# A change to a kernel

A Trainium2 kernel in raw Bass. Each change is traced through the code before it is run; then its result is given, and at the end why.

## The inputs

From the reference program:

~~~python
kernel_name = 'mk_adj_preln_d1_adj_r2_cb8bfc'
_drawn_inputs = setup_inputs
def setup_inputs(seed: int=0):
    np.random.seed(seed)
    _w = jnp.asarray
    def _rec_inputs():
        import jax
        import jax.numpy as jnp
        _gk = jax.random.key(seed)
        x = -0.0002928 + 1 * jax.random.normal(jax.random.fold_in(_gk, 1), (4096, 256), jnp.float32)
        _a = jax.random.bernoulli(jax.random.fold_in(_gk, 2), 0.000976562, (4096, 4096))
        adj = _a.astype(jnp.int32)
        return (x, adj)
    x, adj = _rec_inputs()
    def _L0_gnn_setup():
        import jax, jax.numpy as jnp
        import numpy as np
        N_X, N_NEIGH, D_IN, D_HID, D_OUT = (4096, 4096, 256, 32, 128)
        NEG_BIG = -9000000000000000.0
        key = jax.random.key(seed)
        ks = jax.random.split(key, 16)
        s_in = 1.0 / np.sqrt(D_IN)
        s_hid = 1.0 / np.sqrt(D_HID)
        return {'x': jax.random.normal(ks[0], (N_X, D_IN), jnp.float32), 'neigh': jax.random.normal(ks[1], (N_NEIGH, D_IN), jnp.float32), 'adj': jax.random.randint(ks[2], (N_X, N_NEIGH), 0, 2, jnp.int32), 'Wx1': jax.random.uniform(ks[3], (D_IN, D_HID), jnp.float32, -s_in, s_in), 'bx1': jnp.zeros((D_HID,), jnp.float32), 'Wx2': jax.random.uniform(ks[4], (D_HID, D_HID), jnp.float32, -s_hid, s_hid), 'bx2': jnp.zeros((D_HID,), jnp.float32), 'Wn1': jax.random.uniform(ks[5], (D_IN, D_HID), jnp.float32, -s_in, s_in), 'bn1': jnp.zeros((D_HID,), jnp.float32), 'Wn2': jax.random.uniform(ks[6], (D_HID, D_HID), jnp.float32, -s_hid, s_hid), 'bn2': jnp.zeros((D_HID,), jnp.float32), 'Wv': jax.random.uniform(ks[7], (D_IN, D_OUT), jnp.float32, -s_in, s_in), 'bv': jnp.zeros((D_OUT,), jnp.float32), 'Wfx': jax.random.uniform(ks[8], (D_IN, D_OUT), jnp.float32, -s_in, s_in), 'bfx': jnp.zeros((D_OUT,), jnp.float32)}
    _L0_gnn_all = _L0_gnn_setup()
    _L0_gnn_in = {k: v for k, v in _L0_gnn_all.items() if k in ('neigh', 'Wx1', 'bx1', 'Wx2', 'bx2', 'Wn1', 'bn1', 'Wn2', 'bn2', 'Wv', 'bv', 'Wfx', 'bfx')}
    del _L0_gnn_all
    return {'x': x, 'adj': adj, 'L0_gnn_neigh': _L0_gnn_in['neigh'], 'L0_gnn_Wx1': _L0_gnn_in['Wx1'], 'L0_gnn_bx1': _L0_gnn_in['bx1'], 'L0_gnn_Wx2': _L0_gnn_in['Wx2'], 'L0_gnn_bx2': _L0_gnn_in['bx2'], 'L0_gnn_Wn1': _L0_gnn_in['Wn1'], 'L0_gnn_bn1': _L0_gnn_in['bn1'], 'L0_gnn_Wn2': _L0_gnn_in['Wn2'], 'L0_gnn_bn2': _L0_gnn_in['bn2'], 'L0_gnn_Wv': _L0_gnn_in['Wv'], 'L0_gnn_bv': _L0_gnn_in['bv'], 'L0_gnn_Wfx': _L0_gnn_in['Wfx'], 'L0_gnn_bfx': _L0_gnn_in['bfx']}
def setup_inputs(seed=0):
    import zlib
    import numpy as np
    out = dict(_drawn_inputs(seed))
    spreads = {'L0_gnn_bx1': (0.0, 2.0),
     'L0_gnn_bx2': (0.0, 0.585),
     'L0_gnn_bn1': (0.0, 2.0),
     'L0_gnn_bn2': (0.0, 2.0),
     'L0_gnn_bv': (0.0, 0.1),
     'L0_gnn_bfx': (0.0, 0.1)}
    factors = {'L0_gnn_Wx1': 8.0, 'L0_gnn_Wx2': 8.0, 'L0_gnn_Wn1': 8.0, 'L0_gnn_Wn2': 8.0}
    for name, (base, spread) in spreads.items():
        noise = np.random.default_rng([zlib.crc32(name.encode()), seed]).standard_normal(out[name].shape)
        drawn = base * np.exp(spread * noise) if base else spread * noise
        out[name] = jnp.asarray(drawn.astype(out[name].dtype))
    for name, factor in factors.items():
        out[name] = (out[name] * factor).astype(out[name].dtype)
    return out
~~~

## The kernel

This version passes the check below. Parts that the changes do not touch are left out, as marked.

~~~python
import concourse.bass as bass
from concourse import mybir
from contextlib import ExitStack
def preln_gnn(nc, x, adj, neighT, wide, hidden, out):
    f32, bf16, f16, i32, u32 = (mybir.dt.float32, mybir.dt.bfloat16, mybir.dt.float16, mybir.dt.int32,
                                mybir.dt.uint32)
    ALU = mybir.AluOpType
    ACT = mybir.ActivationFunctionType
    AX = mybir.AxisListType
    P = 128
    N, D = x.shape
    M = adj.shape[1]
    KD = D // P
    R = 4
    G = N // (P * R)
    NT = N // P
    GW = P * R
    H = hidden.shape[0]
    DO = D // 2
    TW = DO + H
    MC = M // P
    Q = M // 512
    BIG = float(2 ** 100)
    EPS = 1e-5
    CELL = 512
    NK = M // CELL
    SEG = 4
    NC = SEG * 8
    NCAND = 3 * NC
    RANKS = 16
    J = 3
    X = RANKS - J
    CH = 2
    E = R * CH
    EXPBITS = 0x7F800000
    ROWBASE = (127 + 9) * 512
    NONE = 8192
    PKX, PKS, PKR, PKQ = 0, X, X + 1, X + 2
    PKW = X + 2 + H
    assert N == M and KD == 2 and CELL * NK == M and NK == 8
    x_v = x.rearrange("(g p r) d -> g p r d", p=P, r=R)
    adj_v = adj.rearrange("(g p r) m -> g p r m", p=P, r=R)
    out_v = out.rearrange("(g p r) d -> g p r d", p=P, r=R)
    PARTS = [[(0, R // 2), (R // 2, R)]] * G
    ROOTS = [(0, 1), (1, 3), (3, 5), (5, 7), (7, 8)]
    ROOTS_BY = [next(n for n, (g0, g1) in enumerate(ROOTS) if g0 <= g < g1) + 1 for g in range(G)]
    PARTS_BY = [sum(len(PARTS[i]) for i in range(g + 1)) for g in range(G)]
    ctx = ExitStack()
    with ctx:
        def sb(name, shape, dt=f32):
            return ctx.enter_context(nc.sbuf_tensor(name, shape, dt))
        def sem(name):
            return ctx.enter_context(nc.semaphore(name))
        table = nc.dram_tensor("table", (M + 1, TW), f32).ap()
        tab_w = table[0:M].rearrange("(g p r) d -> g p r d", p=P, r=R)
        tab_r = table[0:M].rearrange("(c p) d -> p c d", p=P)
        ident = sb("ident", [P, P])
        identb = sb("identb", [P, P], bf16)
        bitdiag = sb("bitdiag", [P, NK, P], bf16)
        before = sb("before", [P, P], bf16)
        ones16 = sb("ones16", [1, P], f16)
        colcode = sb("colcode", [1, CELL], f16)
        onesf = sb("onesf", [P, P])
        onesrow = onesf[0:1, :]
        meanw = sb("meanw", [P, 1])
        colno = sb("colno", [P, CH * P], f16)
        rowno = sb("rowno", [P, P], f16)
        colid = sb("colid", [P, 1])
        negslot = sb("negslot", [P, CH, X])
        nowhere = sb("nowhere", [P, RANKS])
        unused = sb("unused", [P, RANKS])
        halfneg = sb("halfneg", [P, 2 * R])
        wide_all = sb("wide_all", [P, 2 * KD * TW + TW])
        wide_w = {s: wide_all[:, o:o + KD * TW].rearrange("p (k w) -> p k w", k=KD)
                  for s, o in (("n", 0), ("x", KD * TW + TW))}
        bias_n = wide_all[:, KD * TW:KD * TW + TW]
        bias_x = sb("bias_x", [P, TW])
        bias_rows = sb("bias_rows", [P, 2, TW], bf16)
        onesb = sb("onesb", [P, P], bf16)
        hid_w = sb("hid_w", [H, R * H + H + 2])
        w2xT = hid_w[:, 0:R * H]
# ... lines 82 to 88 left out
        vmean = sb("vmean", [1, TW])
        xall = sb("xall", [P, NT, D])
        stats = sb("stats", [P, R, 6])
        meanvar = sb("meanvar", [P, NT, 2])
        vareps = sb("vareps", [P, NT])
        rstd = sb("rstd", [P, NT])
        shift = sb("shift", [P, NT])
        tx = sb("tx", [P, R * H])
        txT = sb("txT", [R * H, P])
        pk = sb("pk", [P, NT, PKW + 1])
        NA = 3
        NB = 3
        adjt = [sb(f"adjt{b}", [P, M], i32) for b in range(NA)]
        bitsall = sb("bitsall", [P, NB, M], bf16)
        bits = [bitsall[:, b, :] for b in range(NB)]
        tab = [t.rearrange("p (r w) -> p r w", r=R) for t in
# ... lines 105 to 107 left out
               [taball[:, b].rearrange("p r w -> p (r w)") for b in range(2)]]
        adjsum = sb("adjsum", [P, NT])
        cand = sb("cand", [P, R, NCAND])
        cand2 = sb("cand2", [P, R, NCAND])
# ... lines 112 to 120 left out
        unmask = [sb(f"unmask{b}", [P, R, RANKS]) for b in range(2)]
        index = [sb(f"index{b}", [P, R, RANKS], u32) for b in range(2)]
        count = sb("count", [P, NT])
        extra = sb("extra", [P, R], bf16)
        ends = sb("ends", [P, NT])
        passed = sb("passed", [P, R, CH * P], f16)
        pick = [sb(f"pick{b}", [P, R, CH * P]) for b in range(2)]
# ... lines 128 to 137 left out
        NCB = 3
        colsall = sb("colsall", [P, NCB, R, J + CH, TW])
        cols = [colsall[:, b] for b in range(NCB)]
        staged = colsall[:].rearrange("p b r j w -> p (b r j w)")[:, 0:NT * D].rearrange("p (g k w) -> p g k w", g=G, k=KD)
        prod = wide_all[:, 0:R * J * H].rearrange("p (r j h) -> p r j h", r=R, j=J)
        prodx = sb("prodx", [P, E, H])
# ... lines 144 to 155 left out
        xprob = sb("xprob", [P, E])
        bad = sb("bad", [P, 2, NT])
        badsum = sb("badsum", [P, 1])
        flag = sb("flag", [1, 1], i32)
        spare = colsall[:].rearrange("p b r j w -> p (b r j w)")
        d_adjt = [adjt[b][:] for b in range(2)]
        L = adjt[2][:].bitcast(f32)
        naT = bitsall[:, 1:NB, :].rearrange("p b m -> p (b m)").bitcast(f32)[0:H + 1, :]
        masked = bits[0]
        V = spare[:, 0:MC * DO].rearrange("p (c d) -> p c d", d=DO)
        na = spare[:, MC * DO:MC * TW].rearrange("p (c h) -> p c h", h=H)
        negpart = [spare[:, MC * TW + 512 * k:MC * TW + 512 * (k + 1)] for k in range(2)]
        PT = [spare[:, MC * TW + 512 * (2 + k):MC * TW + 512 * (3 + k)] for k in range(2)]
        d_q = hgrp[:].rearrange("p r d -> p (r d)")[:, 0:R * (H + 1)].rearrange("p (r h) -> p r h", r=R)
        xag = rowsT[0][0:H + 1, 0, :]
        TAIL = MC * TW + 512 * 4
# ... lines 172 to 178 left out
        psS = [ctx.enter_context(nc.psum_tensor(f"psS{b}", [P, 512], f32)) for b in range(2)]
        psT2 = ctx.enter_context(nc.psum_tensor("psT2", [P, 1024], f32))
        psT = [psT2[:, 512 * k:512 * (k + 1)] for k in range(KD)]
        psW = ctx.enter_context(nc.psum_tensor("psW", [P, 1024], f32))
        psE = ctx.enter_context(nc.psum_tensor("psE", [P, 512], f32))
        psO = ctx.enter_context(nc.psum_tensor("psO", [P, 512], f32))
# ... lines 185 to 200 left out
        NNW, NXW = 1, 3
# ... lines 202 to 230 left out
        bias_ready = sem("bias_ready")
        adj_loaded = [sem(f"adj_loaded{b}") for b in range(NA)]
        adj_read = sem("adj_read")
        searched = sem("searched")
# ... lines 235 to 305 left out
        d_xpose = sem("d_xpose")
        d_pt = [sem(f"d_pt{k}") for k in range(2)]
        d_agg = sem("d_agg")
        d_rinv = sem("d_rinv")
        d_xres = sem("d_xres")
        d_right = sem("d_right")
        d_stored = sem("d_stored")
        pe_gate, dve_gate = sem("pe_gate"), sem("dve_gate")
        NPC = 11
        def tiles(g):
            return slice(R * g, R * (g + 1))
        def groups(g0, g1):
            return slice(R * g0, R * g1)
        def exists(g):
            return 0 <= g < G
        block = ctx.enter_context(nc.Block())
        @block.sync
        def _(sp):
            def load_adj(t):
                if t >= NA:
                    sp.wait_ge(adj_read, t - NA + 1)
                sp.dma_start(adjt[t % NA][:], adj_v[t // R, :, t % R, :]).then_inc(adj_loaded[t % NA], 16)
            def load_x(g):
                sp.dma_start(xall[:, tiles(g), :], x_v[g]).then_inc(x_loaded[g], 16)
            sp.dma_start(wide_all[:, 0:KD * TW + TW], wide[0:P, 0:KD * TW + TW]).then_inc(n_weights_loaded, 16)
            for j in range(1, G, 2):
                sp.dma_start(staged[:, j], neighT[j]).then_inc(n_loaded[j], 16)
            def store(g):
                sp.wait_ge(result_ready, g + 1)
                sp.dma_start(out_v[g], xall[:, tiles(g), :]).then_inc(out_stored, 16)
            load_x(0)
            load_adj(0)
            load_adj(1)
            sp.wait_ge(table_stored[5], 16)
            load_adj(2)
            load_x(1)
            load_adj(3)
            load_x(2)
            for t in range(NA + 1, NT):
                load_adj(t)
                if t in (R, R + 1):
                    load_x(t - 1)
                if t % R == 1 and t >= 2 * R and t // R + 3 < G:
                    load_x(t // R + 3)
                if t >= 17 and t % R == 1:
                    store((t - 17) // R)
            for g in range(R, G):
                store(g)
            sp.wait_ge(flag_ready, 1)
            incomplete = sp.value_load(flag[0:1, 0:1], min_val=0, max_val=1)
            with sp.If(incomplete != 0):
                sp.dma_start(V, tab_r[:, :, 0:DO]).then_inc(d_table, 16)
                sp.dma_start(na, tab_r[:, :, DO:TW]).then_inc(d_table, 16)
                for r in range(2):
                    sp.dma_start(d_adjt[r], adj_v[0, :, r, :]).then_inc(d_adj[r], 16)
                def dense_loads(g, last):
                    sp.wait_ge(d_right, R * g + 1)
                    sp.dma_start(xres, x_v[g, :, :, DO:D]).then_inc(d_xres, 16)
                    for r in range(2, R):
                        sp.wait_ge(d_mask, R * g + r - 1)
                        sp.dma_start(d_adjt[r % 2], adj_v[g, :, r, :]).then_inc(d_adj[r % 2], 16)
                    for r in range(0 if last else 2):
                        sp.wait_ge(d_mask, R * g + r + 3)
                        sp.dma_start(d_adjt[r], adj_v[g + 1, :, r, :]).then_inc(d_adj[r], 16)
                with sp.Fori(0, G - 1) as g:
                    dense_loads(g, False)
                dense_loads(G - 1, True)
            sp.wait_ge(out_stored, 16 * G)
        @block.gpsimd
        def _(pool):
            nfilled = [0]
            def fill(t, v):
                nc.gpsimd.memset(t, v).then_inc(filled, 1)
                nfilled[0] += 1
            def select(m, op, fill_, base, mult=1, step=-1, n=P):
                pool.wait_ge(filled, nfilled[0])
                nc.gpsimd.affine_select(out=m, in_=m, compare_op=op, fill=fill_, base=base,
                                        pattern=[[step, n]], channel_multiplier=mult).then_inc(filled, 1)
                nfilled[0] += 1
            def count_up(t, n, base, mult=0, step=1):
                nc.gpsimd.iota(t, pattern=[[step, n]], base=base, channel_multiplier=mult,
                               allow_small_or_imprecise_dtypes=True).then_inc(consts_ready, 1)
            def add_values(j):
                pool.wait_ge(tab_ready, j + 1)
                pool.wait_ge(vsum_added, j)
                nc.gpsimd.tensor_tensor(vsum, vsum, tab[j][:, :, 0:DO], ALU.add).then_inc(vsum_added, 1)
            def roots(n):
                g0, g1 = ROOTS[n]
                ts = groups(g0, g1)
                pool.wait_ge(var_ready, R * g1)
                nc.gpsimd.tensor_scalar(vareps[:, ts], meanvar[:, ts, 1], EPS, None, ALU.add).then_inc(vareps_ready, 1)
                pool.wait_ge(vareps_ready, n + 1)
                nc.gpsimd.tensor_tensor(rstd[:, ts], vareps[:, ts], halfneg[:, 0:R * (g1 - g0)], ALU.pow).then_inc(rstd_ready, 1)
            def gather(g):
                b = g % NCB
                def own(r):
                    for j in range(J):
                        nc.gpsimd.indirect_dma_start(cols[b][:, r, j, :], None, table[:, :],
                                                     bass.IndirectOffsetOnAxis(ap=index[g % 2][:, r, j:j + 1], axis=0),
                                                     bounds_check=bound, oob_is_err=False).then_inc(gathered[b], 16)
                def others():
                    pool.wait_ge(xindex_ready, g + 1)
                    for e in range(E):
                        if g == G - 1 and e == E - 2:
                            pool.sem_inc(last_rows, 1)
                        nc.gpsimd.indirect_dma_start(cols[b][:, e // CH, J + e % CH, :], None, table[:, :],
                                                     bass.IndirectOffsetOnAxis(ap=xindex[:, e:e + 1], axis=0),
                                                     bounds_check=bound, oob_is_err=False).then_inc(xgathered[b], 16)
                if g >= NCB:
                    pool.wait_ge(mixed, g - NCB + 1)
                for i, (r0, r1) in enumerate(PARTS[g]):
                    if i == 1 and g in (0, 1, 3, 5):
                        roots((0, 1, 3, 5).index(g) + 1)
                    pool.wait_ge(index_ready, PARTS_BY[g] - len(PARTS[g]) + i + 1)
                    for r in range(r0, r1):
                        own(r)
                others()
            fill(ident[:], 0.0)
            select(ident[:], ALU.not_equal, 1.0, 0)
            fill(vsum, 0.0)
            fill(identb[:], 0.0)
            fill(before[:], 1.0)
            fill(nowhere[:], float(2 ** 20))
            fill(unused[:], -BIG)
            select(identb[:], ALU.not_equal, 1.0, 0)
            select(before[:], ALU.is_ge, 0.0, -1, -1, 1)
            count_up(colcode[:], CELL, 0)
            count_up(colno[:], CH * P, 0)
            count_up(rowno[:], P, 1)
            count_up(colid[:], 1, 0, 1)
            nc.gpsimd.iota(negslot[:], pattern=[[P, CH], [-1, X]], base=0, channel_multiplier=0,
                           allow_small_or_imprecise_dtypes=True).then_inc(consts_ready, 1)
            pool.wait_ge(filled, nfilled[0])
            nc.gpsimd.memset(nowhere[:, 0:1], float(M + 257)).then_inc(consts_ready, 1)
            nc.gpsimd.memset(unused[:, 0:1], 0.0).then_inc(consts_ready, 1)
            nc.gpsimd.memset(halfneg[:], -0.5).then_inc(consts_ready, 1)
            nc.gpsimd.memset(vmean[:], 0.0).then_inc(consts_ready, 1)
            nc.gpsimd.memset(ones16[:], 1.0).then_inc(consts_ready, 1)
            nc.gpsimd.memset(spare[:, NT * D:], 0.0).then_inc(consts_ready, 1)
            nc.gpsimd.iota(pk[:, :, PKR:PKR + 1], pattern=[[0, NT]], base=-1, channel_multiplier=-1,
                           allow_small_or_imprecise_dtypes=True).then_inc(consts_ready, 1)
            for j in range(G):
                add_values(j)
                if j == 5:
                    roots(0)
            pool.wait_ge(vmean_copied, 1)
            nc.gpsimd.dma_start(table[M:M + 1, :], vmean[:]).then_inc(mean_stored, 16)
            for j in range(G):
                pool.wait_ge(table_stored[j], 16)
            pool.wait_ge(mean_stored, 16)
            pool.wait_ge(consts_ready, NPC + 1)
            pool.wait_ge(wide_made, G)
            bound = pool.to_reg(M)
# ... lines 459 to 461 left out
        def _(pe):
# ... lines 463 to 475 left out
            def wide_n(j):
                pe.wait_ge(n_loaded[j], 16)
                if j >= 2:
                    pe.wait_ge(tab_ready, j - 1)
                for r in range(R):
                    for k in range(KD):
                        o = 512 * (r // 2) + TW * (r % 2)
                        last = nc.tensor.matmul(psN[j % 2][:, o:o + TW], staged[:, j, k, r * P:(r + 1) * P],
                                                wide_w["n"][:, k, :], start=k == 0, stop=k == KD - 1)
                last.then_inc(wide_made, 1)
            def wide_x(g):
# ... lines 487 to 492 left out
                for r in range(R):
# ... lines 494 to 497 left out
                    for k in range(KD):
                        last = nc.tensor.matmul(psW[:, o:o + TW], rowsT[g % 2][:, k, r * P:(r + 1) * P],
                                                wide_w["x"][:, k, :], start=False, stop=r % 2 == 1 and k == KD - 1)
                last.then_inc(wide_made, 1)
            def turn_tx(g):
                pe.wait_ge(tanh_x, g + 1)
                nc.tensor.transpose(psTx, tx[:], ident[:]).then_inc(tx_turned, 1)
            def make_q(g):
                pe.wait_ge(txT_copied, g + 1)
                nc.tensor.matmul(psQ, onesrow, qb[:].rearrange("p r h -> p (r h)"), start=True, stop=False)
                nc.tensor.matmul(psQ, txT[:], qw[:].rearrange("p r h -> p (r h)"), start=False,
                                 stop=True).then_inc(q_made, 1)
            def prepare():
                nc.tensor.matmul(psPrep, w2xT, w2nT, start=True, stop=True).then_inc(qw_made, 1)
            def prepare_bias():
                pe.wait_ge(qw_ready, 1 + R)
                nc.tensor.matmul(psPrep[0:1, :], b2x, w2nT, start=True, stop=True).then_inc(qw_made, 1)
            def search(t):
                b, c = t % 2, t % NB
                pe.wait_ge(adj_read, t + 1)
                if t >= 2:
                    pe.wait_ge(cells_kept, SEG * (t - 1))
                nc.tensor.matmul(psS[b][:], ones16[:], colcode[:], start=True, stop=False)
                for k in range(NK):
                    last = nc.tensor.matmul(psS[b][:], bitdiag[:, k, :], bits[c][:, k * CELL:(k + 1) * CELL],
                                            start=False, stop=k == NK - 1)
                last.then_inc(searched, 1)
            def place_extra(g):
                pe.wait_ge(extra_ready, PARTS_BY[g])
                if g > 0:
                    pe.wait_ge(got_ready, g)
                else:
                    pe.wait_ge(vmean_copied, 1)
                    pe.wait_ge(qw_ready, 2 + R)
                nc.tensor.matmul(psStart, before[:], extra[:], start=True, stop=True).then_inc(start_made, 1)
            def pick_extra(g):
                pe.wait_ge(pick_ready, R * (g + 1))
                pe.wait_ge(start_copied, g + 1)
                pe.wait_ge(ends_ready, g + 1)
                pe.wait_ge(pkx_ready, PARTS_BY[g])
                pe.wait_ge(q_ready, g + 1)
                for e in range(E):
                    r, c = e // CH, e % CH
                    last = nc.tensor.matmul(psPick[:, e, :], pick[g % 2][:, r, c * P:(c + 1) * P], pk[:, R * g + r, 0:PKW],
                                            start=True, stop=True)
                last.then_inc(picked, 1)
            def spread_scores(g):
                pe.wait_ge(spread_ready, g + 1)
                pe.wait_ge(pickT_ready, g + 1)
                if g > 0:
                    pe.wait_ge(result_ready, g)
                for e in range(E):
                    last = nc.tensor.matmul(psSpread[:, e // CH, :], pickT[g % 2][:, e, :], spread[:, e, :],
                                            start=e % CH == 0, stop=e % CH == CH - 1)
                last.then_inc(spread_made, 1)
            def give_back(g):
                pe.wait_ge(pnorm_ready, g + 1)
                for e in range(E):
                    r, c = e // CH, e % CH
                    last = nc.tensor.matmul(psBack[:, e, :], pick[g % 2][:, r, c * P:(c + 1) * P], pnorm[:, r, J:RANKS],
                                            start=True, stop=True)
                last.then_inc(back_made, 1)
            def mix(g):
                b = g % NCB
                pe.wait_ge(xweighted, g + 1)
                pe.wait_ge(backx_ready, g + 1)
                for e in range(E):
                    r, c = e // CH, e % CH
                    last = nc.tensor.matmul(psMix[:, r, :], pickT[g % 2][:, e, :], cols[b][:, r, J + c, 0:DO],
                                            start=c == 0, stop=c == CH - 1)
                last.then_inc(mixed, 1)
            def check():
                pe.wait_ge(check_step, 6)
                nc.tensor.matmul(psCheck, onesf[:], badsum[:], start=True, stop=True).then_inc(check_sum, 1)
            def warm_up(n):
                pe.wait_ge(qw_ready, 2 + R)
                for k in range(n):
                    nc.tensor.matmul(psO[:], identb[:], bitdiag[:, 0:4, :].rearrange("p k w -> p (k w)"), start=True, stop=True)
            def keep_warm(n):
                pe.wait_ge(cells_kept, SEG * NT)
                for k in range(n):
                    nc.tensor.matmul(psS[0][:], bitdiag[:, k % NK, :], bits[(NT - 1) % NB][:, 0:CELL], start=True, stop=True)
            pe.wait_ge(n_weights_loaded, 16 * NNW)
            for j in range(G):
# ... lines 582 to 608 left out
            for i in range(-1, G):
                f = i + 2
                if i == G - 2:
                    keep_warm(8)
                if i >= 0 and exists(i + 1):
                    place_extra(i + 1)
                if i == G - 2:
                    keep_warm(7)
                if exists(f):
                    search(R * f + 1)
                if i >= 0 and exists(i + 1):
                    pick_extra(i + 1)
                if i == G - 1:
# ... lines 622 to 648 left out
            with pe.If(incomplete != 0):
# ... lines 650 to 658 left out
                with pe.Fori(0, G) as g:
# ... lines 660 to 665 left out
                    for r in range(R):
# ... lines 667 to 673 left out
                        def weights_T(u):
                            pe.wait_ge(d_pt[u % 2], (Q // 2) * t + u // 2 + 1)
                            for c in range(4):
                                last = nc.tensor.transpose(dbank[2 + u % 2][:, c * P:(c + 1) * P],
                                                           L[:, (4 * u + c) * P:(4 * u + c + 1) * P], ident[:])
                            last.then_inc(d_xpose, 1)
# ... lines 680 to 682 left out
                        for u in range(Q):
# ... lines 684 to 686 left out
                            for c in range(4):
                                last = nc.tensor.matmul(dbank[4][:, 0:DO], PT[u % 2][:, c * P:(c + 1) * P], V[:, 4 * u + c, :],
                                                        start=(u == 0 and c == 0), stop=(u == Q - 1 and c == 3))
                        last.then_inc(d_agg, 1)
        @block.scalar
        def _(act):
# ... lines 693 to 696 left out
            act.dma_start(bias_x[:], wide[P, 0:TW].partition_broadcast(P)).then_inc(x_weights_loaded, 16)
            def read_adj(t):
                act.wait_ge(adj_loaded[t % NA], 16 * (t // NA + 1))
                if t >= NB:
                    act.wait_ge(searched, t - NB + 1)
                if t == NB - 1:
                    act.wait_ge(vsum_added, 6)
                    for j in range(3, 6):
                        act.wait_ge(table_stored[j], 16)
                nc.scalar.activation(bits[t % NB], adjt[t % NA][:], ACT.Relu,
                                     accum_out=adjsum[:, t:t + 1]).then_inc(adj_read, 1)
            def copy_T(g):
                act.wait_ge(turned, g + 1)
                if g >= 2:
                    act.wait_ge(wide_made, G + g - 1)
                else:
                    act.wait_ge(vsum_added, g + 2)
                    act.wait_ge(table_stored[g + 1], 16)
                nc.scalar.activation(rowsT[g % 2][:].rearrange("p k w -> p (k w)"), psT2[:], ACT.Copy).then_inc(T_copied, 1)
            def tanh_rows(j):
                act.wait_ge(tab_ready, j + 1)
                nc.scalar.activation(tab[j][:, :, DO:TW], tab[j][:, :, DO:TW], ACT.Tanh).then_inc(tanh_n, 1)
                act.wait_ge(tanh_n, j + 1)
                act.dma_start(tab_w[j], tab[j]).then_inc(table_stored[j], 16)
            def normalise(g):
                act.wait_ge(shift_ready, g + 1)
                act.wait_ge(x_loaded[g], 16)
                if g > 0:
                    act.wait_ge(turned, g)
                else:
                    act.wait_ge(vsum_added, 1)
                    act.wait_ge(table_stored[0], 16)
                for r in range(R):
                    t = R * g + r
                    nc.scalar.activation(hgrp[:, r, :], xall[:, t, :], ACT.Relu, scale=rstd[:, t:t + 1],
                                         bias=shift[:, t:t + 1]).then_inc(h_ready, 1)
            def tanh_hid(g):
                act.wait_ge(left_ready, g + 1)
                if g > 0:
                    act.wait_ge(tx_turned, g)
                nc.scalar.activation(tx[:].rearrange("p (a c h) -> p a c h", a=2, c=2), psW_v[:, :, :, DO:TW],
                                     ACT.Tanh).then_inc(tanh_x, 1)
            def copy_txT(g):
                act.wait_ge(tx_turned, g + 1)
                if g > 0:
                    act.wait_ge(q_made, g)
                nc.scalar.activation(txT[:], psTx, ACT.Copy).then_inc(txT_copied, 1)
            def keep_picked(g):
                act.wait_ge(picked, g + 1)
                if g >= 2:
                    act.wait_ge(prodx_ready, g - 1)
                nc.scalar.activation(got[g % 2][:], psPick, ACT.Copy).then_inc(got_ready, 1)
            def extra_rows(g):
                b = g % 2
                act.wait_ge(got_ready, g + 1)
                if g >= 2:
                    act.wait_ge(mixed, g - 1)
                if g == 1:
                    for j in (6, 7):
                        act.wait_ge(table_stored[j], 16)
                for e in range(E):
                    nc.scalar.activation(pickT[b][:, e, :], rowno[:], ACT.Square, bias=got[b][:, e, PKR:PKR + 1]).then_inc(away_from, 1)
                act.wait_ge(away_from, E * (g + 1))
                nc.scalar.activation(pickT[b], pickT[b], ACT.Relu, bias=1.0, scale=-1.0).then_inc(pickT_ready, 1)
            def exponentials(g):
                act.wait_ge(shifted, g + 1)
                nc.scalar.activation(prob[:], masked_s[:], ACT.Exp).then_inc(exp_ready, 1)
            for j in range(G):
                tanh_rows(j)
                if j == 4:
                    read_adj(0)
            read_adj(1)
            normalise(0)
            copy_T(0)
            read_adj(2)
            tanh_hid(0)
            copy_txT(0)
            read_adj(3)
            read_adj(R)
            normalise(1)
            keep_picked(0)
            read_adj(R + 1)
            for i in range(-1, G):
                f = i + 2
                if exists(f):
                    copy_T(f)
                    read_adj(R * f + 2)
                if i >= 0 and exists(i + 1):
                    keep_picked(i + 1)
                if exists(i + 1):
                    extra_rows(i + 1)
                if exists(i):
                    exponentials(i)
                if exists(f):
                    read_adj(R * f + 3)
                if exists(f + 1):
                    normalise(f + 1)
                    read_adj(R * (f + 1))
                if exists(f):
                    tanh_hid(f)
                    copy_txT(f)
                if exists(f + 1):
                    read_adj(R * (f + 1) + 1)
            act.wait_ge(flag_ready, 1)
            incomplete = act.value_load(flag[0:1, 0:1], min_val=0, max_val=1)
            with act.If(incomplete != 0):
                act.wait_ge(result_ready, G)
                act.sem_inc(d_pt[0], 1)
                act.sem_inc(d_stored, 16)
                with act.Fori(0, G) as g:
                    act.wait_ge(d_qturned, g)
                    nc.scalar.activation(d_q, pk[:, bass.ds(g * R, R), PKQ:PKW + 1], ACT.Copy).then_inc(d_qcopied, 1)
                    act.wait_ge(d_qturned, g + 1)
                    act.wait_ge(d_right, R * g + 1)
                    nc.scalar.activation(xag, dbank[5][0:H + 1, :], ACT.Copy).then_inc(d_xag, 1)
                    for r in range(R):
                        t = R * g + r
                        for q in range(Q):
# ... lines 815 to 828 left out
        def _(dve):
            def table_rows(j):
                dve.wait_ge(wide_made, j + 1)
                if j == 0:
                    dve.wait_ge(n_weights_loaded, 16 * NNW)
                nc.vector.tensor_tensor(tab[j].rearrange("p (a c) w -> p a c w", a=2), psN_v[j % 2],
                                        bias_n.unsqueeze(1).unsqueeze(1).to_broadcast([P, 2, 2, TW]),
                                        ALU.add).then_inc(tab_ready, 1)
            def moments(g):
                dve.wait_ge(x_loaded[g], 16)
                if g > 0:
                    dve.wait_ge(var_ready, R * g)
                for r in range(R):
                    nc.vector.bn_stats(stats[:, r, :], xall[:, R * g + r, :]).then_inc(stats_ready, 1)
                dve.wait_ge(stats_ready, R * (g + 1))
                for r in range(R):
                    nc.vector.bn_aggr(meanvar[:, R * g + r, :], stats[:, r, :]).then_inc(var_ready, 1)
            def shifts(g):
                dve.wait_ge(rstd_ready, ROOTS_BY[g])
                dve.wait_ge(var_ready, R * (g + 1))
                nc.vector.scalar_tensor_tensor(shift[:, tiles(g)], meanvar[:, tiles(g), 0], -1.0, rstd[:, tiles(g)],
                                               ALU.mult, ALU.mult).then_inc(shift_ready, 1)
            def left_half(g):
                dve.wait_ge(wide_made, G + g + 1)
                dve.wait_ge(h_ready, R * (g + 1))
                xl = xall[:, tiles(g), 0:DO].rearrange("p (a c) w -> p a c w", a=2)
                nc.vector.tensor_tensor(xl, psW_v[:, :, :, 0:DO], xl, ALU.add).then_inc(left_ready, 1)
            def keep_q(g):
                dve.wait_ge(q_made, g + 1)
                nc.vector.tensor_copy(pk[:, tiles(g), PKQ:PKW + 1], psQ.rearrange("p (r h) -> p r h", r=R)).then_inc(q_ready, 1)
            def cells(t):
                g, r = t // R, t % R
                dve.wait_ge(searched, t + 1)
                if g > 0 and r == 0:
                    dve.wait_ge(replaced, R * g)
                for s in range(SEG):
                    w = CELL // SEG
                    nc.vector.max(cand[:, r, 8 * s:8 * s + 8], psS[t % 2][:, s * w:(s + 1) * w]).then_inc(cells_kept, 1)
            def rank(g, part):
                r0, r1 = PARTS[g][part]
                n, t0 = r1 - r0, R * g + r0
                q = PARTS_BY[g] - len(PARTS[g]) + part
                dve.wait_ge(cells_kept, SEG * (t0 + n))
                if q > 0:
                    dve.wait_ge(unmask_ready, q)
                for k in range(2):
                    have = cand[:, r0:r1, k * NC:(k + 1) * NC]
                    if k:
                        dve.wait_ge(rest_ready, 2 * q + k)
                    nc.vector.tensor_scalar(topbits[:, r0:r1], have.bitcast(i32), EXPBITS, None, ALU.bitwise_and).then_inc(bits_split, 1)
                    dve.wait_ge(bits_split, 2 * q + k + 1)
                    nc.vector.tensor_tensor(cand[:, r0:r1, (k + 1) * NC:(k + 2) * NC], have, topbits[:, r0:r1].bitcast(f32),
                                            ALU.subtract).then_inc(rest_ready, 1)
                dve.wait_ge(rest_ready, 2 * q + 2)
                for r in range(r0, r1):
                    nc.vector.max(code[:, r, 0:8], cand[:, r, :]).then_inc(ranked, 1)
                for r in range(r0, r1):
                    dve.wait_ge(ranked, 2 * t0 + r - r0 + 1)
                    nc.vector.match_replace(cand2[:, r, :], code[:, r, 0:8], cand[:, r, :], -1.0).then_inc(replaced, 1)
                for r in range(r0, r1):
                    dve.wait_ge(replaced, R * g + r + 1)
                    nc.vector.max(code[:, r, 8:16], cand2[:, r, :]).then_inc(ranked, 1)
            def decode(g, part):
# ... lines 892 to 918 left out
                dve.wait_ge(away_ready, q + 1)
                nc.vector.tensor_tensor(index[b][:, rs], place[:, rs], away[:, rs], ALU.add).then_inc(index_ready, 1)
                nc.vector.tensor_scalar(pk[:, ts, PKX:PKX + X], place[:, rs, J:RANKS], -1.0, float(NONE), ALU.mult,
                                        ALU.add).then_inc(pkx_ready, 1)
            def extra_places(g):
                b = g % 2
                dve.wait_ge(start_made, g + 1)
                nc.vector.tensor_copy(pk[:, tiles(g), PKS], psStart).then_inc(start_copied, 1)
                nc.vector.tensor_tensor(ends[:, tiles(g)], psStart, extra[:], ALU.add).then_inc(ends_ready, 1)
                dve.wait_ge(ends_ready, g + 1)
                if g > 0:
                    dve.wait_ge(pick_ready, R * g)
                for r in range(R):
                    nc.vector.tensor_scalar(passed[:, r, :], colno[:], ends[:, R * g + r:R * g + r + 1], None,
                                            ALU.is_ge).then_inc(passed_ready, 1)
                for r in range(R):
                    dve.wait_ge(passed_ready, R * g + r + 1)
                    nc.vector.scalar_tensor_tensor(pick[b][:, r, :], colno[:], pk[:, R * g + r, PKS:PKS + 1], passed[:, r, :],
                                                   ALU.is_ge, ALU.subtract).then_inc(pick_ready, 1)
# ... lines 938 to 952 left out
            def own_products(g):
                b = g % NCB
                dve.wait_ge(gathered[b], 16 * R * J * (g // NCB + 1))
                nc.vector.tensor_tensor(prod, cols[b][:, :, 0:J, DO:TW],
                                        pk[:, tiles(g), PKQ:PKW].unsqueeze(2).to_broadcast([P, R, J, H]),
                                        ALU.mult).then_inc(prod_ready, 1)
            def own_scores(g):
                b = g % NCB
                own_products(g)
                dve.wait_ge(xgathered[b], 16 * E * (g // NCB + 1))
                nc.vector.tensor_tensor(prodx[:].rearrange("p (r c) h -> p r c h", c=CH), cols[b][:, :, J:J + CH, DO:TW],
                                        got[g % 2][:, :, PKQ:PKW].rearrange("p (r c) h -> p r c h", c=CH),
                                        ALU.mult).then_inc(prodx_ready, 1)
                dve.wait_ge(prod_ready, g + 1)
                nc.vector.tensor_reduce(rawscore[:], prod, AX.X, ALU.add).then_inc(raw_ready, 1)
                dve.wait_ge(prodx_ready, g + 1)
                nc.vector.tensor_reduce(xscore[:], prodx[:], AX.X, ALU.add).then_inc(xscore_ready, 1)
                dve.wait_ge(xscore_ready, g + 1)
                nc.vector.tensor_tensor(spread[:], slot[g % 2][:], xscore[:].unsqueeze(2).to_broadcast([P, E, X]),
                                        ALU.mult).then_inc(spread_ready, 1)
                dve.wait_ge(raw_ready, g + 1)
                nc.vector.tensor_tensor(score[:, :, 0:J], rawscore[:], pk[:, tiles(g), PKW:PKW + 1].to_broadcast([P, R, J]),
                                        ALU.add).then_inc(score_ready, 1)
# ... lines 976 to 988 left out
            def softmax_out(g):
                dve.wait_ge(exp_ready, g + 1)
                nc.vector.tensor_reduce(zsum[:], prob[:], AX.X, ALU.add).then_inc(zsum_ready, 1)
                dve.wait_ge(zsum_ready, g + 1)
                nc.vector.reciprocal(zinv[:], zsum[:]).then_inc(zinv_ready, 1)
                dve.wait_ge(zinv_ready, g + 1)
                nc.vector.tensor_tensor(pnorm[:], prob[:], zinv[:].unsqueeze(2).to_broadcast([P, R, RANKS]),
                                        ALU.mult).then_inc(pnorm_ready, 1)
            def own_sum(g, js):
                b = g % NCB
                dve.wait_ge(pnorm_ready, g + 1)
                dve.wait_ge(h_ready, R * (g + 1))
                for j in js:
                    for r in range(R):
                        if j > 0:
                            dve.wait_ge(own_added, R * (J * g + j - 1) + r + 1)
                        xr = xall[:, R * g + r, DO:D]
                        nc.vector.scalar_tensor_tensor(xr, cols[b][:, r, j, 0:DO], pnorm[:, r, j:j + 1], xr,
                                                       ALU.mult, ALU.add).then_inc(own_added, 1)
            def weigh_extra(g):
                b = g % NCB
                dve.wait_ge(back_made, g + 1)
                nc.vector.tensor_tensor(backx[:], psBack, slot[g % 2][:], ALU.mult).then_inc(backx_ready, 1)
                dve.wait_ge(backx_ready, g + 1)
                nc.vector.tensor_reduce(xprob[:], backx[:], AX.X, ALU.add).then_inc(xprob_ready, 1)
                dve.wait_ge(xprob_ready, g + 1)
                theirs = cols[b][:, :, J:J + CH, 0:DO]
                nc.vector.tensor_tensor(theirs, theirs, xprob[:].rearrange("p (r c) -> p r c", c=CH).unsqueeze(3).to_broadcast([P, R, CH, DO]),
                                        ALU.mult).then_inc(xweighted, 1)
            def result(g):
                dve.wait_ge(mixed, g + 1)
                xr = xall[:, tiles(g), DO:D]
                dve.wait_ge(own_added, R * J * (g + 1))
                nc.vector.tensor_tensor(xr, psMix, xr, ALU.add).then_inc(result_ready, 1)
            def prepare():
                dve.wait_ge(qw_made, 1)
                dve.wait_ge(qw_ready, 1)
                for r in range(R):
                    nc.vector.tensor_copy(qw[r * H:(r + 1) * H, r, :], psPrep[r * H:(r + 1) * H, 0:H + 1]).then_inc(qw_ready, 1)
            def prepare_bias():
                dve.wait_ge(qw_made, 2)
                nc.vector.tensor_copy(qb[:], psPrep[0:1, 0:H + 1].unsqueeze(1).to_broadcast([1, R, H + 1])).then_inc(qw_ready, 1)
# ... lines 1031 to 1037 left out
                dve.wait_ge(bias_ready, 5)
                nc.vector.tensor_tensor(bias_rest[:, 1, :], bias_rest[:, 0, :], bias_part[:, 1, :], ALU.subtract).then_inc(bias_ready, 1)
                dve.wait_ge(bias_ready, 6)
                nc.vector.tensor_copy(bias_part[:, 2, :], bias_rest[:, 1, :]).then_inc(bias_ready, 1)
                dve.wait_ge(bias_ready, 7)
                for i in range(3):
                    nc.vector.tensor_copy(bias_rows[32 * i:32 * i + 1, :, :],
                                          bias_part[32 * i:32 * i + 1, i, :].unsqueeze(1).to_broadcast([1, 2, TW])).then_inc(bias_ready, 1)
            nc.vector.memset(onesf[:], 1.0).then_inc(check_step, 1)
            nc.vector.memset(meanw[:], 1.0 / M).then_inc(check_step, 1)
            nc.vector.memset(qw[:], 0.0).then_inc(qw_ready, 1)
            dve.wait_ge(filled, 2)
            for k in range(NK):
                nc.vector.tensor_scalar(bitdiag[:, k, :], ident[:], float(CELL * 2 ** k), None,
                                        ALU.mult).then_inc(bitdiag_ready, 1)
            nc.vector.memset(onesb[:], 1.0).then_inc(bias_ready, 1)
            nc.vector.memset(bias_rows[:], 0.0).then_inc(bias_ready, 1)
            for j in range(G):
                table_rows(j)
                if j == 4:
                    moments(0)
                if j == 5:
                    shifts(0)
            dve.wait_ge(consts_ready, NPC + 1)
            cells(0)
            prepare()
            dve.wait_ge(mean_made, 1)
            nc.vector.tensor_copy(vmean[:, 0:DO], psMean).then_inc(vmean_copied, 1)
            prepare_bias()
            split_bias()
            cells(1)
            rank(0, 0)
            decode(0, 0)
            left_half(0)
            moments(1)
            cells(2)
            moments(2)
            cells(3)
            shifts(1)
            rank(0, 1)
            keep_q(0)
            decode(0, 1)
            for i in range(-1, G):
                f = i + 2
                if exists(i + 1):
                    extra_places(i + 1)
                if exists(f):
                    cells(R * f)
                if exists(i):
                    own_scores(i)
                if exists(i + 1):
                    extra_index(i + 1)
                if exists(i):
                    softmax_in(i)
                if exists(f):
                    cells(R * f + 1)
                if exists(i):
                    softmax_out(i)
                if exists(i):
                    own_sum(i, range(J if i < G - 1 else J - 1))
                if exists(i + 3):
                    shifts(i + 3)
                if exists(f):
                    if len(PARTS[f]) > 1:
                        rank(f, 0)
                        decode(f, 0)
                    left_half(f)
                    cells(R * f + 2)
                if exists(i):
                    weigh_extra(i)
                if i == G - 1:
                    own_sum(i, [J - 1])
                    dve.wait_ge(check_sum, 1)
                    nc.vector.tensor_scalar(flag[:], psCheck[0:1, :], 0.0, None, ALU.is_gt).then_inc(flag_ready, 1)
                if i == -1:
                    moments(3)
                if exists(i + 5):
                    moments(i + 5)
                if exists(f):
                    cells(R * f + 3)
                if exists(i):
                    result(i)
                if exists(f):
                    rank(f, len(PARTS[f]) - 1)
                    keep_q(f)
                    decode(f, len(PARTS[f]) - 1)
                if i == G - 2:
                    dve.wait_ge(adj_read, NT)
                    nc.vector.tensor_tensor(bad[:, 0, :], adjsum[:], count[:], ALU.not_equal).then_inc(check_step, 1)
                    nc.vector.tensor_scalar(bad[:, 1, :], ends[:], float(CH * P), None, ALU.is_gt).then_inc(check_step, 1)
                    dve.wait_ge(check_step, 4)
                    nc.vector.tensor_reduce(badsum[:], bad[:], AX.XY, ALU.add).then_inc(check_step, 2)
            dve.wait_ge(flag_ready, 1)
            incomplete = dve.value_load(flag[0:1, 0:1], min_val=0, max_val=1)
            with dve.If(incomplete != 0):
                dve.sem_inc(d_leaky, 2)
                dve.sem_inc(d_pt[1], 1)
                dve.sem_inc(d_right, 1)
                dve.sem_inc(d_rinv, 1)
                nc.vector.memset(naT[H:H + 1, :], 1.0).then_inc(d_naT_copied, 1)
                for q in range(Q):
                    dve.wait_ge(d_naT, q + 1)
                    nc.vector.tensor_copy(naT[0:H, q * 512:(q + 1) * 512], dbank[q % 2][0:H, :]).then_inc(d_naT_copied, 1)
                with dve.Fori(0, G) as g:
                    for r in range(R):
                        t = R * g + r
                        dve.wait_ge(d_adj[r % 2], 32 * g + 16 * (r // 2) + 16)
                        nc.vector.tensor_scalar(masked, d_adjt[r % 2], 0.0, -BIG, ALU.is_le, ALU.mult).then_inc(d_mask, 1)
                        for q in range(Q):
                            dve.wait_ge(d_neg, Q * t + q + 1)
                            dve.sem_inc(dve_gate, 1)
                            nc.vector.tensor_tensor_reduce(out=L[:, q * 512:(q + 1) * 512], in0=dbank[q % 2],
# ... lines 1150 to 1168 left out
_WEIGHTS = ["Wx1", "bx1", "Wx2", "bx2", "Wn1", "bn1", "Wn2", "bn2", "Wv", "bv", "Wfx", "bfx"]
def kernel(**inputs):
# ... lines 1171 to 1177 left out
    P, R = 128, 4
    M, D = neigh.shape
    H = Wx1.shape[1]
    neighT = neigh.reshape(M // (P * R), P, R, D // P, P).transpose(0, 4, 3, 2, 1).reshape(M // (P * R), P, D // P, P * R)
    def by_rows(w):
        return w.reshape(D // P, P, -1).transpose(1, 0, 2).reshape(P, -1)
    width = (2 * D // P + 1) * (D // 2 + H)
    wide = np.zeros((P + 1, width), x.dtype)
    wide[:P] = np.concatenate([by_rows(np.concatenate([Wv, Wn1], 1)), np.tile(np.concatenate([bv, bn1]), (P, 1)),
                               by_rows(np.concatenate([Wfx, Wx1], 1))], 1)
    wide[P, :D // 2 + H] = np.concatenate([bfx, bx1])
    hidden = np.concatenate([np.tile(Wx2.T, (1, R)), Wn2.T, bn2[:, None], bx2[:, None]], 1)
    for name, a in (("x", x), ("adj", adj), ("neighT", neighT), ("wide", wide), ("hidden", hidden)):
        a = np.ascontiguousarray(a)
        arrays[name] = a
        args.append(nc.dram_tensor(name, a.shape, mybir.dt.from_np(a.dtype), kind="ExternalInput").ap())
    args.append(nc.dram_tensor("out", arrays["x"].shape, mybir.dt.float32, kind="ExternalOutput").ap())
# ... lines 1195 to 1197 left out
~~~

## The check

Each version is built for the chip and then run in the instruction-level simulator with its race detector on. The run must end, and the outputs must be finite and agree with the reference within bounds. A version can fail by a data race, a semaphore race, a deadlock, NaN or inf, wrong values, a read of memory that it has not written, or a refusal by the build. The simulator fills memory that was never written with NaN and refuses most reads of bytes that still belong to an earlier tile. The race detector takes semaphore waits and drains, with what follows from them, as order. Queue order serves between TensorE's matmuls and transposes, except in the row-tile case below; on another engine it does not order a compute instruction's write after an earlier compute instruction's read, whatever the distance. It also counts as data races, when nothing orders them, two engines on one PSUM bank and 32-partition quadrant, reads included; two matmuls from different row tiles of one tiling mode into one bank and quadrant; and two Pool instructions in which different Q7 cores both read or both write the same 16 partitions, the cores being counted from each operand's start partition. A wait on an engine's compute instruction covers its earlier compute instructions. Most reads of SBUF or PSUM bytes last written under another tensor's name are refused, padding included.

## Change 1, to the kernel above

~~~diff
--- before.py
+++ after.py
@@ -42,7 +42,7 @@
     adj_v = adj.rearrange("(g p r) m -> g p r m", p=P, r=R)
     out_v = out.rearrange("(g p r) d -> g p r d", p=P, r=R)
     PARTS = [[(0, R // 2), (R // 2, R)]] * G
-    ROOTS = [(0, 1), (1, 3), (3, 5), (5, 7), (7, 8)]
+    ROOTS = [(0, 1), (1, 2), (2, 4), (4, 6), (6, 8)]
     ROOTS_BY = [next(n for n, (g0, g1) in enumerate(ROOTS) if g0 <= g < g1) + 1 for g in range(G)]
     PARTS_BY = [sum(len(PARTS[i]) for i in range(g + 1)) for g in range(G)]
     ctx = ExitStack()
@@ -339,17 +339,13 @@
             sp.wait_ge(table_stored[5], 16)
             load_adj(2)
             load_x(1)
-            load_adj(3)
-            load_x(2)
-            for t in range(NA + 1, NT):
+            for t in range(NA, NT):
                 load_adj(t)
-                if t in (R, R + 1):
-                    load_x(t - 1)
+                if t in (R, R + 1, R + 2):
+                    load_x(t - 2)
                 if t % R == 1 and t >= 2 * R and t // R + 3 < G:
                     load_x(t // R + 3)
-                if t >= 17 and t % R == 1:
-                    store((t - 17) // R)
-            for g in range(R, G):
+            for g in range(G):
                 store(g)
             sp.wait_ge(flag_ready, 1)
             incomplete = sp.value_load(flag[0:1, 0:1], min_val=0, max_val=1)
@@ -414,11 +410,13 @@
                 if g >= NCB:
                     pool.wait_ge(mixed, g - NCB + 1)
                 for i, (r0, r1) in enumerate(PARTS[g]):
-                    if i == 1 and g in (0, 1, 3, 5):
-                        roots((0, 1, 3, 5).index(g) + 1)
+                    if i == 1 and g in (0, 2, 4):
+                        roots({0: 1, 2: 3, 4: 4}[g])
                     pool.wait_ge(index_ready, PARTS_BY[g] - len(PARTS[g]) + i + 1)
                     for r in range(r0, r1):
                         own(r)
+                if g == 0:
+                    roots(2)
                 others()
             fill(ident[:], 0.0)
             select(ident[:], ALU.not_equal, 1.0, 0)
@@ -774,8 +772,8 @@
             read_adj(3)
             read_adj(R)
             normalise(1)
+            read_adj(R + 1)
             keep_picked(0)
-            read_adj(R + 1)
             for i in range(-1, G):
                 f = i + 2
                 if exists(f):
@@ -1071,7 +1069,6 @@
             left_half(0)
             moments(1)
             cells(2)
-            moments(2)
             cells(3)
             shifts(1)
             rank(0, 1)
@@ -1083,6 +1080,9 @@
                     extra_places(i + 1)
                 if exists(f):
                     cells(R * f)
+                if i == -1:
+                    moments(2)
+                    moments(3)
                 if exists(i):
                     own_scores(i)
                 if exists(i + 1):
@@ -1109,8 +1109,6 @@
                     own_sum(i, [J - 1])
                     dve.wait_ge(check_sum, 1)
                     nc.vector.tensor_scalar(flag[:], psCheck[0:1, :], 0.0, None, ALU.is_gt).then_inc(flag_ready, 1)
-                if i == -1:
-                    moments(3)
                 if exists(i + 5):
                     moments(i + 5)
                 if exists(f):
~~~

### Trace

1. Hunks in order, with G = 8, R = 4, NT = 32, NA = NB = NCB = 3.
- `ROOTS` becomes (0,1),(1,2),(2,4),(4,6),(6,8): slices of `vareps` and `rstd`, and the thresholds in `ROOTS_BY`.
- SP: `load_adj(3)` joins the loop, `load_x(2..4)` move to t = 4, 5, 6, and all eight stores follow the loop: `xall`, `x_loaded`, `out_stored`.
- Pool: `roots(1)` in gather 0, `roots(3)` in gather 2 and `roots(4)` in gather 4, each between parts; `roots(2)` in gather 0 before `others()`.
- ACT: `read_adj(5)` goes ahead of `keep_picked(0)`.
- DVE (three hunks): `moments(2)` leaves the prologue, `moments(3)` leaves its late place at i = -1, and both run after `cells(4)`.

2. `ROOTS_BY` by hand: g = 0 gives 1, g = 1 gives 2, g = 2 and 3 give 3, g = 4 and 5 give 4, g = 6 and 7 give 5. The waits `pool.wait_ge(var_ready, R * g1)` become 4, 8, 16, 24 and 32. Is any slice wider than `halfneg`? The widest has 2 groups, 8 columns, and `halfneg` is `[P, 2 * R]`. Five calls run in the order 0, 1, 2, 3, 4, so `vareps_ready` reaches n + 1 exactly at call n. The key sets {0, 2, 4} and {0: 1, 2: 3, 4: 4} agree, so there is no missing key.

3. SP: is each x group loaded exactly once? `load_x(0)` and `load_x(1)` come before the loop; t = 4, 5, 6 give `load_x(t - 2)` = 2, 3, 4. The other test, `t % R == 1 and t >= 2 * R and t // R + 3 < G`, gives t = 9 → 5, 13 → 6, 17 → 7, and t = 21 gives 8, refused. All eight are loaded once. `load_adj` still covers 0, 1, 2 and 3 to 31 with the same guard `adj_read >= t - NA + 1`, so the overwrite of `adjt[t % 3]` still follows its reader, and the earlier DMA on that `adj_loaded` semaphore was fully consumed first.

4. Can a late x load stop the DVE for ever? `moments(2)` needs `load_x(2)`, behind `load_adj(4)`, which needs `adj_read` 2. `moments(3)` needs `load_x(3)`, behind `load_adj(5)`, needing 3. ACT runs `read_adj(0..2)` before anything that depends on these moments: `normalise(1)` comes after `read_adj(4)` and needs no later shift than `shifts(1)`. `moments(4)`, at i = -1, needs `load_adj(6)`, thus `adj_read` 4, also reached by then. `moments(5)` at i = 0 needs `load_adj(9)`, `adj_read` 7; `moments(6)` at i = 1 needs `load_adj(13)`, 11; `moments(7)` at i = 2 needs `load_adj(17)`, 15. By those points the DVE has passed `cells(10)`, `cells(14)` and `cells(18)`, whose searches already required more reads than that. No cycle forms here.

5. Stores: does anything wait for an early store? The only printed wait on `out_stored` is the final `16 * G`. Each `store(g)` still waits `result_ready >= g + 1`, and `result(g)` itself waits `own_added`, so the left and right halves are done. No later load reuses an `xall` group. SP stalling at `store(0)` holds up no `load_x` or `load_adj`, since every one of those is already issued. The eight increments of 16 sum to 128, as the final wait asks.

6. Pool and DVE together, first group. `shifts(1)` waits `rstd_ready` 2, from `roots(1)`, which follows part 0 of gather 0. Part 0 needs `index_ready` 1 from `decode(0, 0)`, earlier on the DVE, and `roots(1)` needs `var_ready` 8 from `moments(1)`, also earlier. Gather 0 then waits `index_ready` 2, from `decode(0, 1)`, before the DVE loop. Next `roots(2)` waits `var_ready` 16. Could that wait need something that `others()` supplies? At i = -1 the DVE does `extra_places(0)`, `cells(4)`, `moments(2)`, `moments(3)`, then `extra_index(0)`. `extra_places(0)` needs `start_made` from PE, and `cells(4)` needs `searched` 5, thus `read_adj(4)`, which ACT does before `normalise(1)`. None waits on gathered rows: `own_scores` first runs at i = 0. So 16 is reached, and `others()` gets its `xindex_ready` afterwards.

7. `shifts(2)` at i = -1 waits `rstd_ready` 3. Previously the second call covered group 2; now it needs `roots(2)`, whose `var_ready` 16 comes from moments standing ahead of `shifts(2)` in the same DVE queue. `shifts(3)` at i = 0 uses the same call. The wait closes without help from later DVE work.

8. Middle: `shifts(4)` at i = 1 needs 4, from `roots(3)` in gather 2. Its `var_ready` 24 needs `moments(5)`, at i = 0; `index_ready` 5 needs `decode(2, 0)`, also i = 0. Ahead of it Pool needs `xindex_ready` 2, from `extra_index(1)` at i = 0, and gather 2 has no `mixed` wait. Last: `shifts(6)` at i = 3 needs 5, from `roots(4)` in gather 4. That needs `mixed` 2 (`weigh_extra(1)`, i = 1), `xindex_ready` 4 (`extra_index(3)`, i = 2), `index_ready` 9 (`decode(4, 0)`, i = 2) and `var_ready` 32 (`moments(7)`, i = 2). All precede i = 3. `shifts(7)` at i = 4 is covered too.

9. ACT: `read_adj(5)` waits `adj_loaded[2]` 32 and `searched` 3. Could search 2 sit behind something that needs `keep_picked(0)`? The PE prologue is partly left out. The printed dependencies bound it: `pick_extra(0)` waits `pick_ready` 4, which follows `cells(3)` on the DVE, which waits `searched` 4. So in the kernel that passes, search 2 is already issued before `pick_extra(0)`, the instruction that `keep_picked(0)` waits for. `load_adj(5)` needs `adj_read` 3 only. The write of `bits[2]` follows its reader, search 2, by `searched` 3. `keep_picked(0)` then waits `picked` 1 unchanged; `read_adj(5)` merely no longer waits for it.

10. Races on the moved DVE work. `stats` is reused: `moments(2)` waits `var_ready` 8 and `moments(3)` waits 12, so earlier `bn_aggr` reads are done; `stats_ready` 12 and 16 guard the reads of new statistics. The order of calls is 0, 1, 2, 3, 4 to 7, matching those counts. Does `left_half(2)` overwrite `xall` while `bn_stats` still reads it? It waits `h_ready` 12, which follows `shift_ready`, and `shifts(2)` itself waits `var_ready` 12, after `stats_ready`. Ordered. The Trainium skill's VectorE page warns that its drain does not make a dependent read safe; here the dependences carry semaphore waits.

11. Pool: `tensor_tensor(rstd ... ALU.pow)` waits `vareps_ready` n + 1 after the add. The GPSIMD page says consecutive Pool instructions are not a barrier between cores; this wait orders the pair, and different calls write disjoint column slices. `normalise` reads `rstd` after `shift_ready`, which follows `rstd_ready`. Operands and engines are the same types as before, all in SBUF, so legality is unaltered.

12. Values: every group still receives mean, variance, root and shift once, from its own columns. No arithmetic constant changes. The riskiest new access is `roots(2)` reading `meanvar` for groups 2 and 3 inside gather 0; `pool.wait_ge(var_ready, R * g1)` with 16 closes it, and the moments before `extra_index(0)` keep it from deadlocking. The left-out PE prologue leaves a small residue of doubt. The forecast is a pass.

Verdict before the run: it passes the check (chance of passing: 93 in 100).

### Result

The version passed the check. It also gave the right result on a Trainium2 chip.

## Why change 1 passed

A near version deadlocked:

~~~text
DeadlockException: Deadlock detected!
simulate(): machine quiescent with 5 timeline(s) still parked — deadlock:
  Core 0: DVE waits for PL, PL waits for DVE.
  The program has branches, so an instruction said to be still to come may never run.
  Core 0: DVE is stuck at I-3590 (EventSemaphore, just before kernel.py:847): rstd_ready (Sem143) is 3 and must be >= 4. PL I-383 (TensorTensor, kernel.py:394) would add 1, but comes 7 instructions after I-374, where PL is stuck; 1 more instruction would add to it.
[cut]
~~~

From that version to this one:

~~~diff
--- before.py
+++ after.py
@@ -411,6 +411,6 @@
                     pool.wait_ge(mixed, g - NCB + 1)
                 for i, (r0, r1) in enumerate(PARTS[g]):
-                    if i == 1 and g in (0, 3, 5):
-                        roots({0: 1, 3: 3, 5: 4}[g])
+                    if i == 1 and g in (0, 2, 4):
+                        roots({0: 1, 2: 3, 4: 4}[g])
                     pool.wait_ge(index_ready, PARTS_BY[g] - len(PARTS[g]) + i + 1)
                     for r in range(r0, r1):
~~~

The easiest break is a ring between DVE and Pool over the late roots. `shifts(4)` runs at i = 1, ahead of `decode(3, 0)` in the same DVE queue, and needs `rstd_ready` 4, which `roots(3)` supplies because `ROOTS` now puts group 4 in `(4, 6)`. Pool reaches `roots(3)` only after part 0 of its gather.

`roots({0: 1, 2: 3, 4: 4}[g])` puts it in gather 2. Part 0 there waits `index_ready` 5, from `decode(2, 0)` at i = 0, one pass before `shifts(4)`. `var_ready` 24 comes from `moments(5)`, also at i = 0.

The near version put it in gather 3, whose part 0 waits `index_ready` 7 from `decode(3, 0)`, queued behind `shifts(4)`. The message shows DVE stuck with `rstd_ready` at 3, needing 4, and Pool's adding `TensorTensor` I-383 still ahead of it, after I-374. The part of the message shown does not name the semaphore at I-374, but 7 instructions before the `pow` lies in part 0, where the `index_ready` wait is the only wait.

In the kernel before the change, the call in gather 3 covered `(5, 7)`, first needed by `shifts(5)` at i = 2, so that place was safe. The rule comes from the code's queue order and waits: a root must not depend on DVE work queued after the shift that consumes it.

The trace in hindsight. The forecast was right. Step 8 decided it: it lists what `roots(3)` and `roots(4)` need and finds the DVE work behind each of them queued before `shifts(4)` and `shifts(6)`; `mixed` itself is added by PE, after `weigh_extra(1)`. Recounted: `index_ready` 5 and 9, `mixed` 2, `xindex_ready` 2 and 4, `var_ready` 24 and 32. 

The same ring for `roots(4)` in gather 5 would need `index_ready` 11 from `decode(5, 0)` at i = 3, behind `shifts(6)`; the near version had that place too, but it stopped before reaching it.

Steps 6, 8 and 9 lean on left-out bodies, `decode`, `extra_index` and the PE prologue. The pass settles the open doubt about that prologue in the simulator, and the separate chip run gave the right result.

To carry over. When a group boundary or call site of work shared between two in-order queues moves, list each wait ahead of the call and check that its producer stands before the first consumer in the other queue, pass by pass.
